# A change to a kernel

A Trainium2 kernel in raw Bass. Each change is traced through the code before it is run; then its result is given, and at the end why.

## The inputs

From the reference program:

~~~python
kernel_name = 'mk_decoder_preln_d2_seqx_r8_2b75ac'
~~~

The reference program's inputs, by name, type and shape:

~~~text
x: float32 [1, 1024, 128]
ctx_1024: float32 [1, 6404, 128]
L0_attn_Wq: float32 [128, 128]
L0_attn_bq: float32 [128]
L0_attn_Wk: float32 [128, 128]
L0_attn_bk: float32 [128]
L0_attn_Wv: float32 [128, 128]
L0_attn_bv: float32 [128]
L0_attn_Wfb: float32 [256, 128]
L0_attn_bfb: float32 [128]
L0_attn_Wo: float32 [128, 128]
L0_attn_bo: float32 [128]
L0_attn_g1: float32 [128]
L0_attn_b1: float32 [128]
L0_attn_g2: float32 [128]
L0_attn_b2: float32 [128]
L0_xattn_Wq: float32 [128, 128]
L0_xattn_bq: float32 [128]
L0_xattn_Wk: float32 [128, 128]
L0_xattn_bk: float32 [128]
L0_xattn_Wv: float32 [128, 128]
L0_xattn_bv: float32 [128]
L0_xattn_gamma: float32 [128]
L0_xattn_beta: float32 [128]
L0_ffn_w_freq_real: float32 [128, 128]
L0_ffn_w_freq_imag: float32 [128, 128]
L0_ffn_bias: float32 [128]
L1_attn_q_proj: float32 [128, 128]
L1_attn_k_proj: float32 [128, 128]
L1_attn_v_proj: float32 [128, 128]
L1_attn_o_proj: float32 [128, 128]
L1_xattn_W: float32 [128, 128]
L1_xattn_b: float32 [128]
L1_ffn_W1: float32 [8, 128, 512]
L1_ffn_b1: float32 [8, 512]
L1_ffn_W2: float32 [8, 512, 128]
L1_ffn_b2: float32 [8, 128]
L1_ffn_gate_W: float32 [128, 8]
L1_ffn_shared_W: float32 [128, 128]
L1_ffn_shared_b: float32 [128]
L1_ffn_gamma: float32 [128]
L1_ffn_beta: float32 [128]
~~~

## The kernel

This version passes the check below. Parts that the changes do not touch are left out, as marked.

~~~python
from contextlib import ExitStack
import concourse.bass as bass
from concourse import mybir
ALU = mybir.AluOpType
ACT = mybir.ActivationFunctionType
AX = mybir.AxisListType
F32 = mybir.dt.float32
F16 = mybir.dt.float16
BF16 = mybir.dt.bfloat16
P = 128
TOKENS = 1024
TT = TOKENS // P
HALF = 512
HT = HALF // P
CTX = 6404
KT = CTX // P
TAIL = CTX - KT * P
HEADS, HD = 16, 8
GROUPS = 4
HPG = HEADS // GROUPS
STRIP = 32
EXPERTS, HIDDEN = 8, 512
HC = HIDDEN // P
RING = 5
STEP = 2 * RING
MASKED = -1.0e30
SQ = ["ident", "L0_attn_Wq", "L0_attn_Wk", "L0_attn_Wv", "blocks", "wfb_f", "wfb_r", "L0_attn_Wo", "L0_xattn_Wq",
      "xwk_t", "L0_xattn_Wv", "wr", "wi", "cos", "sin", "nsin", "wqc_t", "wkc_t", "wvc_t", "woc_t", "w1x_t",
# ... lines 29 to 34 left out
def decoder_kernel(nc, a, out):
    with ExitStack() as ctx:
        def sb(name, shape, dt=F32):
            return ctx.enter_context(nc.sbuf_tensor(name, shape, dt))
        def sem(name):
            return ctx.enter_context(nc.semaphore(name))
        PS = ctx.enter_context(nc.psum_tensor("PS", [P, 8, HALF], F32))
        X = sb("X", [P, TT, P])
        XN = sb("XN", [P, TT, P])
        XT = sb("XT", [P, TOKENS])
        NAT = sb("NAT", [P, TT, P])
        BIG = sb("BIG", [P, (KT + 1) * HALF])
        CT = sb("CT", [P, 2, CTX], F16)
# ... lines 48 to 68 left out
        SQUARES = sb("SQUARES", [P, len(SQ), P])
        W = {n: SQUARES[:, k, :] for k, n in enumerate(SQ)}
        COLUMNS = sb("COLUMNS", [P, len(COLS)])
        C = {n: COLUMNS[:, k:k + 1] for k, n in enumerate(COLS)}
        ROWS_ALL = sb("ROWS_ALL", [P, len(ROWS), P])
        R = {n: ROWS_ALL[:, k, :] for k, n in enumerate(ROWS)}
# ... lines 75 to 88 left out
        ident = W["ident"]
        s_x, s_sq, s_late, s_vec, s_mask, s_ctx, s_out = (sem(n) for n in (
            "x_loaded", "early_squares_loaded", "late_squares_loaded", "vectors_loaded", "masks_loaded", "context_loaded", "out_stored"))
        s_const = sem("constants_set")
        s_stats, s_aggr, s_var, s_rstd, s_normed, s_turned, s_xt = (sem(n) for n in (
            "norm_stats", "norm_aggregated", "norm_variance", "norm_rstd", "norm_applied", "norm_turned", "norm_xt"))
        s_gained, s_gain_added = sem("norm_gained"), sem("norm_gain_added")
        s_ctx_turned, s_ctx_hi, s_ctx_lo, s_ctx_kept, s_idh = (sem(n) for n in (
            "context_turned", "context_high", "context_low", "context_kept", "fp16_identity"))
        calls = {"norm": 0}
        def norm_stage(src, dst, eps, scale=1.0, bias=0.0, turn=True, loaded=None, alongside=None,
# ... lines 100 to 108 left out
            with nc.Block() as block:
                @block.vector
                def _(dve):
                    if loaded is not None:
                        dve.wait_ge(loaded, 16)
                    def statistics(h):
                        for t in range(h * HT, (h + 1) * HT):
                            dve.bn_stats(ST[:, t, :], src[:, t, :]).then_inc(s_stats, 1)
# ... lines 117 to 120 left out
                        own = slice(h * HT, (h + 1) * HT)
                        dve.tensor_scalar(VE[:, own], MV[:, own, 1], eps, None, ALU.add).then_inc(s_var, 1)
                    def apply(h):
                        dve.wait_ge(s_rstd, 2 * n + h + 1)
                        for t in range(h * HT, (h + 1) * HT):
                            dve.tensor_scalar(dst[:, t, :], src[:, t, :], MV[:, t, 0:1], RS[:, t:t + 1],
                                              ALU.subtract, ALU.mult).then_inc(s_normed, 1)
                        if gain is not None:
                            own = slice(h * HT, (h + 1) * HT)
                            dve.wait_ge(s_normed, n * TT + (h + 1) * HT)
                            dve.tensor_tensor(dst[:, own, :], dst[:, own, :],
# ... lines 132 to 134 left out
                            dve.tensor_tensor(X[:, own, :], X[:, own, :], dst[:, own, :], ALU.add
# ... lines 136 to 141 left out
                def _(pool):
                    for h in range(2):
                        own = slice(h * HT, (h + 1) * HT)
# ... lines 145 to 150 left out
                if store:
                    @block.sync
                    def _(sp):
                        to = out[0].rearrange("(t p) d -> p t d", p=P)
                        for h in range(2):
                            sp.wait_ge(s_gain_added, 2 * gains + h + 1)
                            own = slice(h * HT, (h + 1) * HT)
                            sp.dma_start(to[:, own, :], X[:, own, :]).then_inc(s_out, 16)
# ... lines 159 to 162 left out
                if turn:
                    @block.tensor
                    def _(pe):
                        if with_pe is not None:
                            with_pe(pe)
                        for t in range(TT):
                            pe.wait_ge(s_normed, n * TT + t + 1)
                            pe.transpose(PS[:, t // HT, (t % HT) * P:(t % HT + 1) * P], dst[:, t, :],
                                         ident[:, :]).then_inc(s_turned, 1)
                    @block.scalar
                    def _(act):
                        if with_act is not None:
                            with_act(act)
                        for h in range(2):
                            act.wait_ge(s_turned, turns * TT + (h + 1) * HT)
                            act.activation(XT[:, h * HALF:(h + 1) * HALF], PS[:, h, :], ACT.Identity,
# ... lines 179 to 182 left out
        with nc.Block() as block:
# ... lines 184 to 192 left out
            def _(act):
                act.dma_start(COLUMNS[:, :], a["columns"]).then_inc(s_vec, 16)
                act.dma_start(ROWS_ALL[:, :, :].rearrange("p k d -> p (k d)"), a["rows"].partition_broadcast(P)
# ... lines 196 to 201 left out
        CTX_LOTS = (KT + 3) // 4 + 1
        def lot_of(b):
            if b == CTX_LOTS - 1:
                return VTAIL[:, :], VT16[:, :, :], TAIL, slice(KT * P, CTX)
            tiles = slice(4 * b, min(4 * b + 4, KT))
            return CN[:, tiles, :], CN16[:, :, tiles, :], P, slice(tiles.start * P, tiles.stop * P)
        def round_lots(act, lots):
            act.wait_ge(s_ctx, 32)
            for b in lots:
                whole, parts, _, _ = lot_of(b)
                high = parts[:, 0, :, :] if b < CTX_LOTS - 1 else parts[:, 0, :]
                act.activation(high, whole, ACT.Copy).then_inc(s_ctx_hi, 1)
        def rest_lots(pool, lots):
            for b in lots:
                whole, parts, _, _ = lot_of(b)
                high, low = ((parts[:, k, :, :] if b < CTX_LOTS - 1 else parts[:, k, :]) for k in range(2))
                pool.wait_ge(s_ctx_hi, b + 1)
                pool.tensor_tensor(low, whole, high, ALU.subtract).then_inc(s_ctx_lo, 1)
        def turned_bank(b):
            return PS[:, 5 + b % 3, :].bitcast(F16).rearrange("p (k q) -> p k q", k=2)
        def turn_lots(pe, lots):
            for b in lots:
                _, parts, rows, cols = lot_of(b)
                pe.wait_ge(s_ctx_lo, b + 1)
                if b >= 3:
                    pe.wait_ge(s_ctx_kept, b - 2)
                for k in range(2):
                    for t in range((cols.stop - cols.start + P - 1) // P):
                        src = parts[:, k, t, :] if b < CTX_LOTS - 1 else parts[:, k, :]
                        mm = pe.transpose(turned_bank(b)[:, k, t * P:t * P + rows], src, IDH[0:rows, 0:rows])
                mm.then_inc(s_ctx_turned, 1)
        def keep_lots(eng, lots, on_vector=False):
            for b in lots:
                cols = lot_of(b)[3]
                to, turned = CT[:, :, cols], turned_bank(b)[:, :, 0:cols.stop - cols.start]
                eng.wait_ge(s_ctx_turned, b + 1)
                if on_vector:
                    eng.tensor_copy(to, turned).then_inc(s_ctx_kept, 1)
                else:
                    eng.activation(to, turned, ACT.Copy).then_inc(s_ctx_kept, 1)
        def early_loads(sp):
            sp.wait_ge(s_sq, 16)
            sp.wait_ge(s_vec, 32)
        def late_loads(sp):
            sp.wait_ge(s_late, 16)
            sp.wait_ge(s_mask, 16)
        norm_stage(X, XN, 1e-5, turn=False, loaded=s_x, alongside=early_loads)
        norm_stage(XN, XN, 1e-6, scale=C["L0_attn_g1"][:, 0:1], bias=C["L0_attn_b1"][:, 0:1])
        PADW = TOKENS + 4
        CHUNKS = 3
        CW = (TOKENS + 2) // CHUNKS
        TW = CW // 3
        at = KT * P
        LQ, LK, LV = (work(at + i * PADW, PADW) for i in range(3))
        at += 3 * PADW
        PR = work(at, 3, TOKENS + 2)
        PV = work(at + 3 * (TOKENS + 2), 3, TOKENS + 2)
        at += 6 * (TOKENS + 2)
        LM = work(at, TOKENS + 2)
        LA = work(at + TOKENS + 2, TOKENS + 2)
        LRN = sb("LRN", [TW, CHUNKS, 3, HEADS])
        LRW = sb("LRW", [TW, CHUNKS, 3 * HEADS, HD])
        s_lrw, s_lp, s_lq, s_pad, s_prod, s_lsc, s_lmx, s_lsub, s_lexp, s_lsum, s_lst, s_lrc, s_lex, s_lpv, s_lpa, s_la, s_lz, s_lzc = (
            sem(n) for n in (
                "local_recip_repeated", "local_projected", "local_qkv", "local_padded", "local_products", "local_scores", "local_max",
                "local_shifted", "local_exp", "local_sums", "local_sums_turned", "local_recip", "local_recip_spread",
                "local_values", "local_values_added", "local_out", "local_joined", "local_join_copied"))
        HALVES = [(0, 0), (1, 0), (0, 1), (1, 1), (2, 0), (2, 1)]
        CENTRES = [slice(c * CW, (c + 1) * CW) for c in range(CHUNKS)]
        TURN_BANK = (6, 7, 1)
# ... lines 272 to 278 stand in the diff
            @block.tensor
            def _(pe):
                for k, (i, h) in enumerate(HALVES):
                    w = ("L0_attn_Wq", "L0_attn_Wk", "L0_attn_Wv")[i]
                    pe.matmul(PS[:, k, :], W[w], XT[:, h * HALF:(h + 1) * HALF], start=True,
                              stop=True).then_inc(s_lp, 1)
                def scores(c):
                    pe.wait_ge(s_lq, 3 if c == 0 else 6)
                    if c == 2:
                        pe.wait_ge(s_lsub, 1)
                    for j in range(3):
                        pe.wait_ge(s_prod, 3 * c + j + 1)
                        mm = pe.matmul(PS[:, 3 * (c % 2) + j, 0:CW], W["blocks"], PR[:, j, CENTRES[c]], start=True,
                                       stop=True)
                    mm.then_inc(s_lsc, 1)
                def turn_sums(c):
                    pe.wait_ge(s_lsum, 2 * c + 2)
                    for k in range(3):
                        mm = pe.matmul(PS[0:TW, TURN_BANK[c], k * HEADS:(k + 1) * HEADS],
                                       LM[:, c * CW + k * TW:c * CW + (k + 1) * TW], ident[:, 0:P:HD], start=True,
                                       stop=True)
                    mm.then_inc(s_lst, 1)
                def spread(c):
                    pe.wait_ge(s_lrw, c + 1)
                    for k in range(3):
                        mm = pe.matmul(PS[:, SPREAD_BANK[c], k * TW:(k + 1) * TW],
                                       LRW[:, c, k * HEADS:(k + 1) * HEADS, :].rearrange("p h d -> p (h d)"),
                                       ident[0:TW, 0:TW], start=True, stop=True)
                    mm.then_inc(s_lex, 1)
                def join(c):
                    pe.wait_ge(s_la, c + 1)
                    pe.wait_ge(s_lsub, 3)
                    for t in TILES_AT[c]:
                        o = PS[:, MIX_BANK[t // HT], (t % HT) * P:(t % HT + 1) * P]
                        pe.matmul(o, LA[:, t * P:(t + 1) * P], W["wfb_f"], start=True, stop=False)
                        pe.matmul(o, LA[:, t * P + 2:(t + 1) * P + 2], W["wfb_r"], start=False, stop=False)
                        pe.matmul(o, XT[:, t * P:(t + 1) * P], ident, start=False, stop=True).then_inc(s_lz, 1)
                scores(0)
                scores(1)
                scores(2)
                turn_sums(0)
                turn_sums(1)
                spread(0)
                turn_sums(2)
                spread(1)
                join(0)
                spread(2)
                join(1)
                join(2)
            @block.scalar
            def _(act):
                act.activation(IDH[:, :], ident, ACT.Copy).then_inc(s_idh, 1)
                for k, (i, h) in enumerate(HALVES):
                    v, b = ((LQ, "L0_attn_bq"), (LK, "L0_attn_bk"), (LV, "L0_attn_bv"))[i]
# ... lines 333 to 336 left out
                for c in range(CHUNKS):
# ... lines 338 to 340 left out
                    act.activation(PR[:, :, CENTRES[c]], PR[:, :, CENTRES[c]], ACT.Exp,
                                   scale=float(HD) ** -0.5).then_inc(s_lexp, 1)
                for c in range(CHUNKS):
                    act.wait_ge(s_lrc, c + 1)
                    act.activation(LRW[:, c, :, :], LRN[:, c, :, :].rearrange("p k h -> p (k h)").unsqueeze(2)
                                   .broadcast_to([TW, 3 * HEADS, HD]), ACT.Copy).then_inc(s_lrw, 1)
# ... lines 347 to 362 left out
            def _(dve):
# ... lines 364 to 384 left out
                def invert(c):
                    dve.wait_ge(s_lst, c + 1)
                    dve.reciprocal(LRN[:, c, :, :], PS[0:TW, TURN_BANK[c], 0:3 * HEADS].rearrange(
                        "p (k h) -> p k h", h=HEADS)).then_inc(s_lrc, 1)
# ... lines 389 to 425 left out
        s_fa, s_fac, s_fm, s_fmc = (sem(n) for n in ("mix_parts", "mix_parts_copied", "mix_matrix", "mix_matrix_copied"))
        def mixing_products(pe):
            pe.wait_ge(s_late, 16)
            pe.matmul(PS[:, 2, 0:P], W["wr"], W["cos"], start=True, stop=False)
            pe.matmul(PS[:, 2, 0:P], W["wi"], W["sin"], start=False, stop=True).then_inc(s_fa, 1)
            pe.matmul(PS[:, 3, 0:P], W["wi"], W["cos"], start=True, stop=False)
            pe.matmul(PS[:, 3, 0:P], W["wr"], W["nsin"], start=False, stop=True).then_inc(s_fa, 1)
            pe.wait_ge(s_fac, 2)
            pe.matmul(PS[:, 2, 0:P], AMT[:, 0, :], W["cos"], start=True, stop=False)
            pe.matmul(PS[:, 2, 0:P], AMT[:, 1, :], W["nsin"], start=False, stop=True).then_inc(s_fm, 1)
        def mixing_copies(act):
            for k in range(2):
                act.wait_ge(s_fa, k + 1)
                act.activation(AMT[:, k, :], PS[:, 2 + k, 0:P], ACT.Copy).then_inc(s_fac, 1)
            act.wait_ge(s_fm, 1)
            act.activation(MIX[:, :], PS[:, 2, 0:P], ACT.Copy, scale=1.0 / P).then_inc(s_fmc, 1)
        norm_stage(NAT, NAT, 1e-6, scale=C["L0_attn_g2"][:, 0:1], bias=C["L0_attn_b2"][:, 0:1], alongside=late_loads,
                   with_pe=lambda pe: (mixing_products(pe), turn_lots(pe, LOTS_TURNED[0])),
                   with_act=lambda act: (mixing_copies(act), keep_lots(act, LOTS_TURNED[0])))
        lin = {"n": 0}
        s_lin, s_linb, s_ling, s_linx, s_lwait = (sem(n) for n in ("linear_done", "linear_biased", "linear_gelu", "linear_added", "linear_weights"))
        def linear_stage(weight, bias_row, gelu, meanwhile=None, lots=()):
# ... lines 448 to 451 left out
            with nc.Block() as block:
# ... lines 453 to 455 left out
                def _(pe):
                    for t in range(TT):
                        pe.matmul(PS[:, t // HT, (t % HT) * P:(t % HT + 1) * P], XT[:, t * P:(t + 1) * P],
# ... lines 459 to 483 left out
        linear_stage(W["L0_attn_Wo"][:, :], R["L0_attn_bo"], True, lots=LOTS_TURNED[1])
        s_q, s_qs, s_qf, s_qh, s_ql, s_cb, s_cbs = (sem(n) for n in (
            "cross_q", "cross_q_biased", "cross_q_folded", "cross_q_high", "cross_q_low", "cross_key_bias", "cross_key_bias_kept"))
        s_sc, s_scc, s_mx, s_mxf, s_mt, s_mr, s_dg, s_mb = (sem(n) for n in (
            "cross_scores", "cross_scores_copied", "cross_max", "cross_max_joined", "cross_max_turned",
            "cross_max_rows", "cross_max_diagonal", "cross_max_spread"))
        s_sub, s_pr, s_pv, s_sv, s_sp, s_ot = (sem(n) for n in (
            "cross_shifted", "cross_probs", "cross_values", "cross_sum_vector", "cross_sum_pool", "cross_out_turned"))
        s_va, s_vb = sem("values_in_a"), sem("values_in_b")
        s_l, s_rl, s_on, s_of = sem("cross_sums"), sem("cross_sum_recip"), sem("cross_out"), sem("cross_finished")
# ... lines 494 to 496 left out
        def query_stage(w_query, query_bias, w_fold, key_bias, lots=()):
            n = xc["n"]
            with nc.Block() as block:
                @block.tensor
                def _(pe):
                    for h in range(2):
                        pe.matmul(PS[:, h, :], w_query, XT[:, h * HALF:(h + 1) * HALF], start=True,
# ... lines 504 to 513 left out
                def _(act):
# ... lines 515 to 518 left out
                    for h in range(2):
                        act.wait_ge(s_qf, 2 * n + h + 1)
                        act.activation(QH[:, h * HALF:(h + 1) * HALF], PS[:, 2 + h, :], ACT.Copy).then_inc(s_qh, 1)
# ... lines 522 to 537 left out
        def attend_stage(values_of, scores_of, meanwhile=None):
# ... lines 539 to 554 left out
            def in_steps(eng, part):
                for u in range(STEP):
                    part(0, u, True)
                with eng.Fori(1, STEPS) as i:
                    for u in range(STEP):
                        part(i, u, False)
            with nc.Block() as block:
                if meanwhile is not None:
                    block.gpsimd(meanwhile)
                if v is not None:
                    @block.sync
                    def _(sp):
                        lots = nv * 2 * STEPS
                        def lot(i, k, first):
                            if not first:
                                sp.wait_ge(s_pv, vbase + (i - 1) * STEP + (k + 1) * RING)
                            src = ctx_main[:, bass.ds(i * STEP + k * RING, RING), :]
                            sp.dma_start(VR[:, k * RING:(k + 1) * RING, :], src
# ... lines 573 to 579 left out
                def _(pe):
# ... lines 581 to 596 left out
                    def part(i, u, first):
# ... lines 598 to 601 left out
                    in_steps(pe, part)
# ... lines 603 to 633 left out
                def _(act):
# ... lines 635 to 638 left out
                    def keep(i, u):
# ... lines 640 to 644 left out
                        to = BIG[:, bass.ds(i * (STEP * HALF) + u * HALF, HALF)]
                        act.activation(to, PS[:, u % SCORE_BANKS, :], ACT.Copy).then_inc(s_scc, 1)
                    def part(i, u, first):
# ... lines 648 to 651 left out
                    in_steps(act, part)
# ... lines 653 to 655 left out
                    if s is not None:
# ... lines 657 to 662 left out
                        act.activation(tail_slot, PS[0:TAIL, 0, :], ACT.Copy).then_inc(s_scc, 1)
# ... lines 664 to 667 left out
                def _(dve):
# ... lines 669 to 689 left out
                    def part(i, u, first):
# ... lines 691 to 700 left out
                    in_steps(dve, part)
# ... lines 702 to 731 left out
                if v is not None:
                    @block.gpsimd
                    def _(pool):
                        def part(i, u, first):
# ... lines 736 to 745 left out
                        in_steps(pool, part)
# ... lines 747 to 754 left out
        def mix_stage(w_value, dst, base, meanwhile=None, loads=None):
            n = xc["n"]
            with nc.Block() as block:
# ... lines 758 to 767 left out
                def _(dve):
                    for t in range(TT):
                        dve.wait_ge(s_on, n * TT + (t // HT + 1) * HT)
                        dve.scalar_tensor_tensor(out=dst[:, t, :], in0=PS[:, t // HT, (t % HT) * P:(t % HT + 1) * P],
                                                 scalar=RL[:, t:t + 1], in1=base[:, t, :], op0=ALU.mult,
                                                 op1=ALU.add).then_inc(s_of, 1)
            xc["n"] += 1
        ROLES = ((0, 0), (0, 1), (1, 0), (0, 2), (2, 0), (1, 1))
        PAIRS_ALL = HEADS // 2
        HROWS = P // 2
        MAXROW = HD * len(ROLES)
        def work16(at, *shape):
            v = BIG[:, at:at + shape[0] * shape[1] // 2].bitcast(BF16)
            return v.rearrange("p (a b) -> p a b", b=shape[1])
        QS = work16(0, HEADS, TOKENS)
        KS = work16(8192, PAIRS_ALL, TOKENS)
        VA = work(12288, TT, HEADS, STRIP)
        PB = work(16384, 3 * HPG, HALF).rearrange("p (s i) q -> p s i q", i=HPG)
        QP = work16(16384, 3, TOKENS)
        KP = work16(17920, 3, TOKENS)
        AT3 = work(22528, GROUPS - 1, TOKENS)
        AT = [AT3[:, g, :] for g in range(GROUPS - 1)] + [OT[:, :]]
        RST = sb("RST", [P, 2, HALF])
        LOTS = 2 * GROUPS
        MXC = sb("MXC", [P, LOTS, HT, HPG, 2])
        MXN = sb("MXN", [P, HT, HPG])
        MXL = sb("MXL", [P, HT, HPG])
        MXP = sb("MXP", [P, HT, HPG, 3], BF16)
        MP = sb("MP", [3 * HPG, HALF], BF16)
        s_cq0, s_ck1, s_cv0 = (sem(n) for n in ("causal_q_cleared", "causal_k_ones", "causal_v_set"))
        TWO_ONES = 1.0 + 0x3F80 * 2.0 ** -23
        def clear_queries(pool, k):
            heads = slice(k * HEADS // 2, (k + 1) * HEADS // 2)
            pool.memset(QS[:, heads, :].bitcast(F32), 0.0).then_inc(s_cq0, 1)
        def ones_in_keys(pool, a):
            pool.memset(KS[HROWS * a + STRIP:HROWS * (a + 1), :, :].bitcast(F32), TWO_ONES).then_inc(s_ck1, 1)
        def ones_in_values(pool):
            pool.memset(VA, 0.0).then_inc(s_cv0, 1)
            pool.wait_ge(s_cv0, 1)
            pool.memset(VA[:, :, :, HD:HD + 1], 1.0).then_inc(s_cv0, 1)
        norm_stage(X, XN, 1e-5, with_pe=lambda pe: turn_lots(pe, LOTS_TURNED[2]),
                   with_act=lambda act: keep_lots(act, LOTS_TURNED[2]))
        def over_tokens(row):
            return row.unsqueeze(1).broadcast_to([P, TT, P])
        s_pb = sem("rows_added")
        def add_biases(pool):
            pool.tensor_tensor(XN[:, :, :], XN[:, :, :], over_tokens(R["L0_xattn_bv"]), ALU.add).then_inc(s_pb, 1)
            pool.tensor_tensor(X[:, :, :], X[:, :, :], over_tokens(R["L0_xattn_beta"]), ALU.add).then_inc(s_pb, 1)
        query_stage(W["L0_xattn_Wq"][:, :], C["L0_xattn_bq"][:, 0:1], W["xwk_t"][:, :], C["L0_xattn_bk"][:, 0:1],
                    lots=LOTS_TURNED[3])
        attend(add_biases)
        mix_stage(W["L0_xattn_Wv"], NAT, XN, meanwhile=ones_in_values)
        norm_stage(NAT, NAT, 1e-5, turn=False, gain=R["L0_xattn_gamma"], pool_after=lambda pool: clear_queries(pool, 0))
# ... lines 821 to 868 stand in the diff
                    dve.wait_ge(s_ch, u + 1)
                    if u >= 2:
                        dve.wait_ge(s_cl, u - 1)
                    dve.tensor_tensor(RST[:, u % 2, :], PS[:, u, :], parts(u)[0], ALU.subtract).then_inc(s_cr1, 1)
# ... lines 873 to 886 stand in the diff
                    dve.tensor_copy(VA[:, h * HT:(h + 1) * HT, :, 0:HD],
                                    PS[:, 4 + h, :].rearrange("p (t h d) -> p t h d", h=HEADS, d=HD)
# ... lines 889 to 895 stand in the diff
        s_c2, s_c2e, s_c2v, s_c2a = (sem(n) for n in ("causal_scores", "causal_probs", "causal_mixed", "causal_mix_kept"))
        SHORT_AT_END = 2
        LOT = ([(g, 0) for g in range(GROUPS - SHORT_AT_END)] + [(g, 1) for g in range(GROUPS)]
               + [(g, 0) for g in range(GROUPS - SHORT_AT_END, GROUPS)])
        TURN_AFTER = 6
        WHILE_TURNED = 10
        ITEMS, LAST_ROW = [], []
        for lot, (g, h) in enumerate(LOT):
            rows_of_lot = [("rows", lot, t, c, i) for t in range(h * HT, (h + 1) * HT) for c in range(h + 1)
                           for i in range(HPG)]
            if lot >= 1:
                rows_of_lot.insert(TURN_AFTER, ("turn", lot - 1))
# ... lines 908 to 913 stand in the diff
        END2 = START2[1:] + [N2]
        def columns(h, k):
            first = max(0, k * P - h * HALF)
            return first, HALF - first
        def row_width(t, c):
            return min(HALF, (t + 1) * P - c * HALF)
        def item_work(item):
            return 0 if item[0] == "turn" else row_width(item[2], item[3]) + 64
        def plan():
            turn_at = [ITEMS.index(("turn", lot)) + 1 for lot in range(LOTS)]
            ahead = turn_at[0] + WHILE_TURNED
            done, per_step = ahead, []
            for n in range(N2):
                quota = 0.0
                for lot in range(LOTS):
                    steps = START2[lot] - 2 - n
                    if turn_at[lot] > done:
                        need = sum(item_work(i) for i in ITEMS[done:turn_at[lot]])
                        mine = columns(LOT[STEPS2[n][0]][1], STEPS2[n][1])[1]
                        span = sum(columns(LOT[STEPS2[m][0]][1], STEPS2[m][1])[1] for m in range(n, n + max(steps, 1)))
                        quota = max(quota, need * mine / span)
                upto = done
                while upto < len(ITEMS) and quota > 0:
                    quota -= item_work(ITEMS[upto])
                    upto += 1
                if len(ITEMS) - upto == 1:
                    upto += 1
                per_step.append(range(done, upto))
                done = upto
            return ahead, per_step
        AHEAD, WITH_STEP = plan()
        BANK = [((4, 5, 7, 0, 1, 2, 3)[j % 7] if j < AHEAD else (4, 5, 7)[j % 3]) for j in range(len(ITEMS))]
        USER_BEFORE = [max([m for m in range(j) if BANK[m] == BANK[j]], default=None) for j in range(len(ITEMS))]
# ... lines 947 to 952 stand in the diff
                        pe.wait_ge(s_c1m, USER_BEFORE[j] + 1)
                    if item[0] == "turn":
                        pe.wait_ge(s_c1n, 3 * (item[1] + 1))
                        for t in range(HT):
                            mm = pe.matmul(PS[0:3 * HPG, b, t * P:(t + 1) * P],
                                           MXP[:, t, :, :].rearrange("p i k -> p (i k)"), IDB[:, :],
                                           start=True, stop=True)
                        mm.then_inc(s_c1, 1)
# ... lines 961 to 966 stand in the diff
                    pe.matmul(PS[:, b, 0:width], QS[:, g * HPG + i, t * P:(t + 1) * P],
                              KS[:, 2 * g + i // 2, c * HALF:c * HALF + width], start=not diagonal, stop=True,
                              skip_group_check=True).then_inc(s_c1, 1)
                def scores(n, pair):
                    lot, k = STEPS2[n]
                    g, h = LOT[lot]
                    first, width = columns(h, k)
                    diagonal = k * P >= h * HALF
                    if n >= 1:
                        pe.wait_ge(s_c2e, 2 * n + pair - 1)
                    b = 2 * pair
                    if diagonal:
                        for a in range(2):
                            pe.matmul(PS[:, b + a, 0:P], IDB[:, :], MASKT[:, :], start=True, stop=False,
                                      skip_group_check=True)
                    for a in range(2):
                        mm = pe.matmul(PS[:, b + a, 0:width], KS[:, 2 * g + pair, k * P:(k + 1) * P],
                                       QS[:, g * HPG + 2 * pair + a, h * HALF + first:(h + 1) * HALF],
                                       start=not diagonal, stop=True, skip_group_check=True)
                    mm.then_inc(s_c2, 1)
                def values(n):
                    lot, k = STEPS2[n]
                    g, h = LOT[lot]
                    first, width = columns(h, k)
                    if k == 0 and lot >= 1:
                        pe.wait_ge(s_c2a, lot)
                    pe.wait_ge(s_c2e, 2 * (n + 1))
                    for i in range(HPG):
                        mm = pe.matmul(PS[STRIP * i:STRIP * (i + 1), 6, first:HALF], VA[:, k, g * HPG + i, :],
# ... lines 996 to 1003 stand in the diff
                for n in range(N2):
                    lot, k = STEPS2[n]
                    if k == 0:
                        pe.wait_ge(s_c1q, 16 * HPG * (lot + 1))
                    mine = WITH_STEP[n]
                    scores(n, 0)
                    for j in mine[:len(mine) // 2]:
                        pass1(j)
                    scores(n, 1)
                    for j in mine[len(mine) // 2:]:
                        pass1(j)
                    if n >= 1:
                        values(n - 1)
                values(N2 - 1)
            @block.scalar
            def _(act):
                def keep(lot):
# ... lines 1021 to 1026 stand in the diff
                    for pair in range(2):
                        act.wait_ge(s_c2, 2 * n + pair + 1)
                        if n >= 3:
                            act.wait_ge(s_c2v, n - 2)
                        act.activation(PB[:, n % 3, 2 * pair:2 * pair + 2, 0:width],
                                       PS[:, 2 * pair:2 * pair + 2, 0:width], ACT.Exp,
                                       scale=float(HD) ** -0.5).then_inc(s_c2e, 1)
                    if k == 0 and lot >= 1:
                        keep(lot - 1)
                keep(LOTS - 1)
            @block.vector
            def _(dve):
                def join(lot):
                    dve.wait_ge(s_c1m, LAST_ROW[lot])
                    if lot >= 1:
                        dve.wait_ge(s_c1k, 3 * lot)
                    dve.tensor_tensor(MXL[:, :, :], MXC[:, lot, :, :, 0], MXC[:, lot, :, :, 1],
                                      ALU.max).then_inc(s_c1j, 1)
                for j, item in enumerate(ITEMS):
                    for lot in range(LOTS):
                        if LOT[lot][1] == 1 and j == LAST_ROW[lot] + 1:
                            join(lot)
                    dve.wait_ge(s_c1, j + 1)
                    if item[0] == "turn":
                        if item[1] >= 1:
                            dve.wait_ge(s_c1q, 16 * HPG * item[1])
                        dve.tensor_copy(MP[:, :], PS[0:3 * HPG, BANK[j], :]).then_inc(s_c1m, 1)
                        continue
                    _, lot, t, c, i = item
                    dve.tensor_reduce(MXC[:, lot, t % HT, i:i + 1, c], PS[:, BANK[j], 0:row_width(t, c)], AX.X,
                                      ALU.max).then_inc(s_c1m, 1)
            @block.gpsimd
            def _(pool):
                for lot, (g, h) in enumerate(LOT):
                    high, middle, low = (MXP[:, :, :, k] for k in range(3))
                    pool.wait_ge(s_c1m, LAST_ROW[lot])
                    if h == 1:
                        pool.wait_ge(s_c1j, sum(x[1] for x in LOT[:lot + 1]))
                        maxima = MXL[:, :, :]
                    else:
                        maxima = MXC[:, lot, :, :, 0]
                    pool.tensor_scalar(MXN[:, :, :], maxima, -1.0, None, ALU.mult).then_inc(s_c1k, 1)
                    if lot >= 1:
                        pool.wait_ge(s_c1m, ITEMS.index(("turn", lot - 1)) + 1)
                    pool.wait_ge(s_c1k, 3 * lot + 1)
                    pool.tensor_copy(high, MXN[:, :, :]).then_inc(s_c1n, 1)
                    pool.wait_ge(s_c1n, 3 * lot + 1)
                    pool.tensor_tensor(MXN[:, :, :], MXN[:, :, :], high, ALU.subtract).then_inc(s_c1k, 1)
                    pool.wait_ge(s_c1k, 3 * lot + 2)
                    pool.tensor_copy(middle, MXN[:, :, :]).then_inc(s_c1n, 1)
                    pool.wait_ge(s_c1n, 3 * lot + 2)
                    pool.tensor_tensor(MXN[:, :, :], MXN[:, :, :], middle, ALU.subtract).then_inc(s_c1k, 1)
                    pool.wait_ge(s_c1k, 3 * lot + 3)
                    pool.tensor_copy(low, MXN[:, :, :]).then_inc(s_c1n, 1)
# ... lines 1081 to 1083 left out
            def _(sp):
                for lot, (g, h) in enumerate(LOT):
                    sp.wait_ge(s_c1m, ITEMS.index(("turn", lot)) + 1)
                    if lot >= 1:
                        sp.wait_ge(s_c1q, 16 * HPG * lot)
                    for i in range(HPG):
                        row = HROWS * (i % 2) + MAXROW
                        sp.dma_start(QS[row:row + 3, g * HPG + i, h * HALF:(h + 1) * HALF],
                                     MP[3 * i:3 * (i + 1), :]).then_inc(s_c1q, 16)
        s_ct1, s_cr, s_ca, s_ct2, s_ca2, s_co, s_cx = (sem(n) for n in (
            "causal_turned", "causal_recip", "causal_divided", "causal_turned_back", "causal_turned_kept",
            "causal_out", "causal_added"))
        RN = sb("RN", [P, TT, HEADS])
        AN = work(16384, TT, P)
        ANT = work(17408, TOKENS)
        with nc.Block() as block:
            @block.tensor
            def _(pe):
# ... lines 1102 to 1111 left out
                for t in range(TT):
                    pe.wait_ge(s_ca2, t // HT + 1)
                    pe.matmul(PS[:, 6 + t // HT, (t % HT) * P:(t % HT + 1) * P], ANT[:, t * P:(t + 1) * P],
                              W["woc_t"][:, :], start=True, stop=True).then_inc(s_co, 1)
            @block.scalar
            def _(act):
                for h in range(2):
                    act.wait_ge(s_ct2, (h + 1) * HT)
                    act.activation(ANT[:, h * HALF:(h + 1) * HALF], PS[:, 4 + h, :], ACT.Copy).then_inc(s_ca2, 1)
            @block.vector
            def _(dve):
                for t in range(TT):
                    src = PS[:, t % 4, :].rearrange("p (h s) -> p h s", s=STRIP)
                    dve.wait_ge(s_ct1, t + 1)
                    dve.reciprocal(RN[:, t, :], src[:, :, HD]).then_inc(s_cr, 1)
                    dve.wait_ge(s_cr, t + 1)
                    dve.tensor_tensor(AN[:, t, :].rearrange("p (h d) -> p h d", d=HD), src[:, :, 0:HD],
                                      RN[:, t, :].unsqueeze(2).broadcast_to([P, HEADS, HD]),
# ... lines 1130 to 1136 left out
        RAW = work(5120, 2, 2, HIDDEN)
# ... lines 1138 to 1152 left out
        WH, WL = (half_words(at, 4 * HIDDEN).rearrange("p (s w h) -> p s w h", s=2, w=2) for at in (10816, 11840))
        HH, HL = (half_words(at, 2 * HC * HALF).rearrange("p (h c q) -> p h c q", h=2, c=HC) for at in (12864, 14912))
        s_wa, s_wb, s_ws, s_wh, s_wl, s_xh, s_xl = (sem(n) for n in (
# ... lines 1156 to 1165 left out
        def split_expert(pool, i, k, free=None):
# ... lines 1167 to 1169 left out
            raw, high, low = RAW[:, k, :, :], WH[:, k, :, :], WL[:, k, :, :]
# ... lines 1171 to 1177 left out
            pool.tensor_tensor(low, raw, high, ALU.subtract).then_inc(s_wl, 1)
        s_fs, s_sb, s_gw, s_b1, s_gl, s_gc, s_ge, s_ct, s_ctc, s_sg, s_b2 = (sem(n) for n in (
# ... lines 1180 to 1189 left out
        query_stage(W["w1x_t"][:, :], C["L1_xattn_b"][:, 0:1], W["L1_xattn_W"][:, :], C["L1_xattn_b"][:, 0:1])
# ... lines 1191 to 1193 left out
        s_ai, s_bc, s_hd, s_h, s_hg, s_hh, s_hl, s_y, s_acc = (sem(n) for n in (
# ... lines 1195 to 1199 left out
        with nc.Block() as block:
# ... lines 1201 to 1218 left out
            def _(pe):
# ... lines 1220 to 1231 left out
                def product(o, high, low, rhs_high, rhs_low, start, stop):
                    pe.matmul(o, high, rhs_high, start=start, stop=False)
                    pe.matmul(o, high, rhs_low, start=False, stop=False)
                    return pe.matmul(o, low, rhs_high, start=False, stop=stop)
                def hidden(i, k, first):
                    slot, h = k // 2, k % 2
                    half = slice(h * HALF, (h + 1) * HALF)
                    if h == 0:
                        pe.wait_ge(s_wl, i * 2 + slot + 1)
                    for c in range(HC):
                        if not (first and k == 0):
                            pe.wait_ge(s_hh, (i * UPP + k - 1) * HC + c + 1)
                        cols = slice(c * P, (c + 1) * P)
                        product(PS[:, c, :], WH[:, slot, 0, cols], WL[:, slot, 0, cols], XH[:, half], XL[:, half],
                                True, True).then_inc(s_h, 1)
                def output(i, k, early):
# ... lines 1248 to 1254 left out
                    for t in range(HT):
                        for c in range(HC):
                            cols, mine = slice(c * P, (c + 1) * P), slice(t * P, (t + 1) * P)
                            mm = product(PS[:, 4 + k % 2, mine], HH[:, h, c, mine], HL[:, h, c, mine],
                                         WH[:, slot, 1, cols], WL[:, slot, 1, cols], c == 0, c == HC - 1)
# ... lines 1260 to 1272 left out
                for t in range(TT):
                    mm = pe.matmul(PS[:, 7, t * EXPERTS:(t + 1) * EXPERTS], XT[:, t * P:(t + 1) * P], GW,
                                   start=True, stop=True)
                mm.then_inc(s_gl, 1)
                for t in range(TT):
                    mm = pe.matmul(PS[:, 4 + t // HT, (t % HT) * P:(t % HT + 1) * P], XT[:, t * P:(t + 1) * P],
                                   W["L1_ffn_shared_W"][:, :], start=True, stop=True)
# ... lines 1280 to 1287 left out
            def _(act):
                def step(i, first):
                    for k in range(UPP):
                        slot, h = k // 2, k % 2
                        if h == 0:
                            act.activation(B1S[:, slot, :], B1[:, bass.ds(i * (2 * HC) + slot * HC, HC)],
                                           ACT.Copy).then_inc(s_bc, 1)
# ... lines 1295 to 1305 left out
                for h in range(2):
                    half = slice(h * HALF, (h + 1) * HALF)
                    act.activation(XH[:, half], XT[:, half], ACT.Copy).then_inc(s_xh, 1)
# ... lines 1309 to 1317 left out
            def _(dve):
                def across(v):
                    return v.unsqueeze(2).broadcast_to([P, TT, EXPERTS])
                for h in range(2):
                    half = slice(h * HALF, (h + 1) * HALF)
                    dve.wait_ge(s_xh, h + 1)
                    dve.tensor_tensor(XL[:, half], XT[:, half], XH[:, half], ALU.subtract).then_inc(s_xl, 1)
# ... lines 1325 to 1377 left out
                def low(i, k):
                    h = k % 2
                    for c in range(HC):
                        dve.wait_ge(s_hh, (i * UPP + k) * HC + c + 1)
                        if c < DVE_ROUNDS:
                            dve.tensor_tensor(HL[:, h, c, :], HID[:, h, c, :], HH[:, h, c, :],
                                              ALU.subtract).then_inc(s_hl, 1)
                        else:
                            dve.tensor_copy(HH[:, h, c, :], HID[:, h, c, :]).then_inc(s_hd, 1)
                    for c in range(DVE_ROUNDS, HC):
                        dve.wait_ge(s_hd, (i * UPP + k) * (HC - DVE_ROUNDS) + c - DVE_ROUNDS + 1)
                        dve.tensor_tensor(HL[:, h, c, :], HID[:, h, c, :], HH[:, h, c, :],
                                          ALU.subtract).then_inc(s_hl, 1)
# ... lines 1391 to 1398 left out
                def step(i, first):
                    for k in range(UPP):
                        low(i, k)
# ... lines 1402 to 1414 left out
def kernel(**inputs):
# ... lines 1416 to 1423 left out
    for name, w in (("wqc_t", "L1_attn_q_proj"), ("wkc_t", "L1_attn_k_proj")):
        f[name] = f[w].reshape(HEADS // 2, 2, HD, P).transpose(1, 2, 0, 3).reshape(P, P).T
# ... lines 1426 to 1434 left out
    f["blocks"] = np.kron(np.eye(HEADS), np.ones((HD, HD))).astype(np.float32)
    f["wfb_f"], f["wfb_r"] = f["L0_attn_Wfb"][0:P], f["L0_attn_Wfb"][P:2 * P]
    f["wr"], f["wi"] = f["L0_ffn_w_freq_real"], f["L0_ffn_w_freq_imag"]
    f["bf_squares"] = np.stack([np.eye(P), np.where(k[None, :] > k[:, None], MASKED, 0.0),
                                np.where(k[:, None] > k[None, :], MASKED, 0.0)], axis=1).astype(bf16)
    f["squares"] = np.stack([f[n] for n in SQ], axis=1)
    f["columns"] = np.stack([f[n] for n in COLS], axis=1)
    f["rows"] = np.concatenate([f[n] for n in ROWS])
    e = np.arange(EXPERTS)
    f["lower"] = (e[None, :] < e[:, None]).astype(np.float32).reshape(-1)
    used = ("x", "ctx_1024", "squares", "bf_squares", "columns", "rows", "lower", "b1_cols", "L1_ffn_b2", "L1_ffn_gate_W",
# ... lines 1446 to 1456 left out
~~~

## The check

Each version is built for the chip and then run in the instruction-level simulator with its race detector on. The run must end, and the outputs must be finite and agree with the reference within bounds. A version can fail by a data race, a semaphore race, a deadlock, NaN or inf, wrong values, a read of memory that it has not written, or a refusal by the build. The simulator fills memory that was never written with NaN and refuses most reads of bytes that still belong to an earlier tile.

## Change 1, to the kernel above

~~~diff
--- before.py
+++ after.py
@@ -272,7 +272,7 @@
         SPREAD_BANK = (6, 7, 0)
         LOTS_ROUNDED = (range(0, 4), range(4, 8), range(8, CTX_LOTS))
         LOTS_SPLIT = (range(0, 3), range(3, CTX_LOTS))
-        LOTS_TURNED = (range(0, 4), range(4, 6), range(6, 10), range(10, CTX_LOTS))
+        LOTS_TURNED = (range(0, 2), range(2, 5), range(5, 9), range(9, CTX_LOTS))
         MIX_BANK = (4, 5)
         TILES_AT = [[t for t in range(TT) if c * CW < (t + 1) * P + 2 <= (c + 1) * CW] for c in range(CHUNKS)]
         with nc.Block() as block:
@@ -821,48 +821,53 @@
         norm_stage(X, XN, 1e-5, pool_after=lambda pool: clear_queries(pool, 1))
         linear_stage(MIX[:, :], R["L0_ffn_bias"], False, lambda pool: ones_in_keys(pool, 0))
         norm_stage(X, XN, 1e-5)
-        s_cp, s_ch, s_cr1, s_cm, s_cl, s_cv, s_cst, s_cst2 = (sem(n) for n in (
-            "causal_projected", "causal_high", "causal_rest", "causal_middle", "causal_low", "causal_values",
-            "causal_stacked", "causal_keys_high_stacked"))
+        POOL_ROLES, ACT_ROLES = (0, 2, 4), (1, 5, 3)
+        s_cst = [sem(f"causal_stacked_{h}") for h in range(2)]
+        s_cst2 = [sem(f"causal_keys_stacked_{h}") for h in range(2)]
+        s_cp, s_ch, s_cr1, s_cm, s_cl, s_cv = (sem(n) for n in (
+            "causal_projected", "causal_high", "causal_rest", "causal_middle", "causal_low", "causal_values"))
         with nc.Block() as block:
             def stack(eng, dst, src, side, roles, done, stacked):
                 if side:
                     eng.wait_ge(s_ck1, 2)
                 else:
                     eng.wait_ge(s_cq0, 2)
-                for r in roles:
-                    part = ROLES[r][side]
-                    eng.wait_ge(done[part][0], done[part][1])
-                    for a in range(2):
-                        row = HROWS * a + HD * r
-                        to = dst[row:row + HD, :, :] if side else dst[row:row + HD, a:HEADS:2, :]
-                        eng.dma_start(to, src[HROWS * a:HROWS * (a + 1), part, :]
-                                      ).then_inc(stacked, 16)
+                for h in range(2):
+                    half = slice(h * HALF, (h + 1) * HALF)
+                    for r in roles:
+                        part = ROLES[r][side]
+                        eng.wait_ge(done[part], 2 * h + side + 1)
+                        for a in range(2):
+                            row = HROWS * a + HD * r
+                            to = dst[row:row + HD, :, half] if side else dst[row:row + HD, a:HEADS:2, half]
+                            eng.dma_start(to, src[HROWS * a:HROWS * (a + 1), part, half]
+                                          ).then_inc(stacked[h], 16)
             @block.gpsimd
             def _(pool):
                 ones_in_keys(pool, 1)
-                stack(pool, KS, KP, 1, (0, 2, 4), ((s_ch, 4),), s_cst2)
+                stack(pool, KS, KP, 1, POOL_ROLES, (s_ch, s_cm, s_cl), s_cst2)
             @block.tensor
             def _(pe):
                 for u in range(4):
-                    w = W["wqc_t"] if u < 2 else W["wkc_t"]
-                    pe.matmul(PS[:, u, :], w[:, :], XT[:, (u % 2) * HALF:(u % 2 + 1) * HALF], start=True,
+                    w = W["wqc_t"] if u % 2 == 0 else W["wkc_t"]
+                    pe.matmul(PS[:, u, :], w, XT[:, (u // 2) * HALF:(u // 2 + 1) * HALF], start=True,
                               stop=True).then_inc(s_cp, 1)
                 for t in range(TT):
                     pe.matmul(PS[:, 4 + t // HT, (t % HT) * P:(t % HT + 1) * P], XT[:, t * P:(t + 1) * P],
                               W["wvc_t"][:, :], start=True, stop=True).then_inc(s_cp, 1)
             def parts(u):
-                cols = slice((u % 2) * HALF, (u % 2 + 1) * HALF)
-                return [(QP if u < 2 else KP)[:, k, cols] for k in range(3)]
+                cols = slice((u // 2) * HALF, (u // 2 + 1) * HALF)
+                return [(QP if u % 2 == 0 else KP)[:, k, cols] for k in range(3)]
             @block.scalar
             def _(act):
-                for u in range(4):
-                    act.wait_ge(s_cp, u + 1)
-                    act.activation(parts(u)[0], PS[:, u, :], ACT.Copy).then_inc(s_ch, 1)
-                for u in range(4):
-                    act.wait_ge(s_cr1, u + 1)
-                    act.activation(parts(u)[1], RST[:, u % 2, :], ACT.Copy).then_inc(s_cm, 1)
-                stack(act, KS, KP, 1, (1, 5, 3), ((s_ch, 4), (s_cm, 4), (s_cl, 4)), s_cst)
+                for h in range(2):
+                    for u in (2 * h, 2 * h + 1):
+                        act.wait_ge(s_cp, u + 1)
+                        act.activation(parts(u)[0], PS[:, u, :], ACT.Copy).then_inc(s_ch, 1)
+                    for u in (2 * h, 2 * h + 1):
+                        act.wait_ge(s_cr1, u + 1)
+                        act.activation(parts(u)[1], RST[:, u % 2, :], ACT.Copy).then_inc(s_cm, 1)
+                stack(act, KS, KP, 1, ACT_ROLES, (s_ch, s_cm, s_cl), s_cst)
             @block.vector
             def _(dve):
                 def rest(u):
@@ -873,14 +878,10 @@
                 def low(u):
                     dve.wait_ge(s_cm, u + 1)
                     dve.tensor_tensor(parts(u)[2], RST[:, u % 2, :], parts(u)[1], ALU.subtract).then_inc(s_cl, 1)
-                rest(0)
-                rest(1)
-                low(0)
-                rest(2)
-                low(1)
-                rest(3)
-                low(2)
-                low(3)
+                for h in range(2):
+                    for part_of in (rest, low):
+                        for u in (2 * h, 2 * h + 1):
+                            part_of(u)
                 dve.wait_ge(s_cv0, 2)
                 for h in range(2):
                     dve.wait_ge(s_cp, 4 + (h + 1) * HT)
@@ -889,7 +890,7 @@
                                     ).then_inc(s_cv, 1)
             @block.sync
             def _(sp):
-                stack(sp, QS, QP, 0, (0, 1, 3, 2, 5, 4), ((s_ch, 2), (s_cm, 2), (s_cl, 2)), s_cst)
+                stack(sp, QS, QP, 0, (0, 1, 3, 2, 5, 4), (s_ch, s_cm, s_cl), s_cst)
         s_c1, s_c1m, s_c1j, s_c1k, s_c1n, s_c1q = (sem(n) for n in (
             "causal_rows", "causal_rows_used", "causal_row_max_joined", "causal_max_rest", "causal_max_part",
             "causal_q_with_max"))
@@ -908,6 +909,7 @@
             ITEMS += rows_of_lot
             LAST_ROW.append(len(ITEMS))
         ITEMS.append(("turn", LOTS - 1))
+        FIRST_OF_HALF_1 = next(j for j, item in enumerate(ITEMS) if item[0] == "rows" and LOT[item[1]][1] == 1)
         STEPS2 = [(lot, k) for lot, (g, h) in enumerate(LOT) for k in range((h + 1) * HT)]
         N2 = len(STEPS2)
         START2 = [STEPS2.index((lot, 0)) for lot in range(LOTS)]
@@ -947,6 +949,9 @@
         with nc.Block() as block:
             @block.tensor
             def _(pe):
+                def wait_for_stacks(h):
+                    pe.wait_ge(s_cst[h], 16 * 2 * (len(ROLES) + len(ACT_ROLES)))
+                    pe.wait_ge(s_cst2[h], 16 * 2 * len(POOL_ROLES))
                 def pass1(j):
                     item, b = ITEMS[j], BANK[j]
                     if USER_BEFORE[j] is not None:
@@ -961,6 +966,8 @@
                         return
                     _, lot, t, c, i = item
                     g, width, diagonal = LOT[lot][0], row_width(t, c), c == t // HT
+                    if j == FIRST_OF_HALF_1:
+                        wait_for_stacks(1)
                     if diagonal:
                         pe.matmul(PS[:, b, width - P:width], IDB[:, :], MASKN[:, :], start=True, stop=False,
                                   skip_group_check=True)
@@ -996,8 +1003,7 @@
                                        PB[:, n % 3, i, 0:width], start=(k == 0),
                                        stop=(k == (h + 1) * HT - 1), skip_group_check=True)
                     mm.then_inc(s_c2v, 1)
-                pe.wait_ge(s_cst, 16 * 3 * len(ROLES))
-                pe.wait_ge(s_cst2, 16 * len(ROLES))
+                wait_for_stacks(0)
                 for j in range(AHEAD):
                     pass1(j)
                 pe.wait_ge(s_c1m, AHEAD)
@@ -1021,6 +1027,8 @@
                     g, h = LOT[lot]
                     act.wait_ge(s_c2v, END2[lot])
                     act.activation(AT[g][:, h * HALF:(h + 1) * HALF], PS[:, 6, :], ACT.Copy).then_inc(s_c2a, 1)
+                act.wait_ge(s_cst[1], 16 * 2 * (len(ROLES) + len(ACT_ROLES)))
+                act.wait_ge(s_cst2[1], 16 * 2 * len(POOL_ROLES))
                 for n in range(N2):
                     lot, k = STEPS2[n]
                     first, width = columns(LOT[lot][1], k)
~~~

### Trace

1. Hunks in order.
 - `LOTS_TURNED` is redrawn: which context lots are transposed in which of four stages (banks 5 to 7, `s_ctx_turned`, `s_ctx_kept`, CT).
 - The projection block: `u` now means (half, Q/K). `s_cst` and `s_cst2` become lists of two. Each stacking DMA is split by token half; `parts`, the ACT order and the DVE order follow.
 - DVE's eight calls become a loop.
 - The sync engine's `done` tuple changes form.
 - `FIRST_OF_HALF_1` is new.
 - `wait_for_stacks(h)` is new on PE.
 - `pass1` waits for half 1 at one item.
 - PE's start waits only for half 0.
 - ACT waits for half 1 before its loop.

2. Lots. KT = 50 and TAIL = 4, so CTX_LOTS = 53//4 + 1 = 14. The old stages held 0-3, 4-5, 6-9, 10-13; the new ones hold 0-1, 2-4, 5-8, 9-13. Every lot is covered once, in order. Lots 2, 3, 5 and 9 move one stage later and none moves earlier, so `pe.wait_ge(s_ctx_lo, b + 1)` is never asked sooner than before.

3. Can `pe.wait_ge(s_ctx_kept, b - 2)` stall? In the linear stage, lot 2 has no wait, lot 3 needs 1 and lot 4 needs 2; both were kept in the previous block. In the norm, lots 5, 6 and 7 need 3, 4 and 5, already there, and lot 8 needs 6, meaning lot 5, kept by ACT in the same block through `with_act`, ahead of ACT's own turns. In the query stage, lot 9 needs 7, lot 12 needs 10 (lot 9 kept) and lot 13 needs 11 (lot 10 kept). The old code also needed lot 10 kept inside this stage for lot 13. Where the query and linear stages place these calls is left out.

4. Banks. Linear lots 2, 3, 4 use banks 7, 5, 6, where 4 and 5 used 6 and 7, so bank 5 is new there. The printed matmuls of that stage write `PS[:, t // HT, ...]`, banks 0 and 1. The remaining query and linear lines are left out; the printed query lines use `PS[:, h, :]` and `PS[:, 2 + h, :]`, that is 0 to 3. Lot 12 already used bank 5 in the query stage, so lot 9 adds no bank there. No printed line conflicts.

5. New numbering of `u`. PE writes bank 0 = Q half 0, bank 1 = K half 0, bank 2 = Q half 1, bank 3 = K half 1: `w = W["wqc_t"] if u % 2 == 0`, with XT columns from `u // 2`. `parts(u)` picks QP or KP by `u % 2` and columns by `u // 2`. These agree. `w` without `[:, :]` is still a slice of SQUARES.

6. Do ACT and DVE advance? ACT: high 0, high 1, middle 0 (s_cr1 ≥ 1), middle 1 (≥ 2), high 2, high 3, middle 2, middle 3. DVE: rest 0, rest 1, low 0, low 1, rest 2, rest 3, low 2, low 3. Rest 0 and 1 need s_ch 1 and 2, which depend on PE only. Low 0 needs s_cm 1, after rest 0. Rest 2 needs s_ch 3, after ACT's middle 1, and s_cl ≥ 1, low 0 done. Rest 3 needs s_ch 4 and s_cl ≥ 2. Low 3 needs s_cm 4. There is no cycle.

7. RST has two slots. Rest 2 rewrites slot 0, read by middle 0 and low 0. `dve.wait_ge(s_cl, u - 1)` gives s_cl ≥ 1, and low 0 itself waited for s_cm ≥ 1, so both readers are done. Low u's read of rest u's result, on the same engine, is ordered through s_cr1, ACT's middle, then s_cm. DVE reads bank u only after ACT's s_ch for it, so the bank has one user at a time.

8. Stacking thresholds: `eng.wait_ge(done[part], 2 * h + side + 1)`. Q half 0 asks 1 (u = 0), K half 0 asks 2 (u = 1), Q half 1 asks 3 and K half 1 asks 4. Each of s_ch, s_cm and s_cl is raised by one engine in the order u = 0 to 3, so the count names the right piece. Pool roles 0, 2, 4 have K part 0, hence s_ch; ACT roles 1, 5 use s_cm and role 3 uses s_cl.

9. DMA shapes. Destination `dst[row:row+HD, a:HEADS:2, half]` is [8, 8, 512] and source is [64, 512]: 32768 elements each, no cast. For KS the eight pairs give the same. Partitions come from dim 0 on both sides, as the Trainium skill requires. Rows are 1 KiB; counts are far below the descriptor limit that it states. Roles have separate rows of 8, and the halves have separate columns, so no two stacking DMAs overlap. The memsets of KS and QS are covered by `s_ck1` ≥ 2 and `s_cq0` ≥ 2.

10. Completion counts. Per half, sync issues 6 roles × 2 = 12 and ACT 3 × 2 = 6, so s_cst[h] ends at 18 × 16 = 288; the wait is 16 × 2 × (6 + 3) = 288. Pool issues 6 per half, so s_cst2[h] ends at 96; the wait is 16 × 2 × 3 = 96. The skill says only the full count proves that DMAs sharing a semaphore have landed. Each wait here asks the whole total of its own half, so half 1's increments cannot fill half 0's count. A single shared semaphore would have had that defect.

11. Does PE touch half 1 too early? LOT begins (0,0), (1,0), (0,1). Lot 0 has 16 items; lot 1 has 16 plus the turn of lot 0 inserted at 6, index 22. AHEAD = 23 + 10 = 33, exactly items 0 to 32, all with t ≤ 3 and c = 0: QS columns below 512, KS columns 0 to width ≤ 512. Lot 2 starts at item 33, which is a rows item, so FIRST_OF_HALF_1 = 33. `pass1` runs j in ascending order, so `wait_for_stacks(1)` precedes every half-1 read in pass 1.

12. Pass 2. Lots 0 and 1 have h = 0, k = 0 to 3: KS columns up to 511 and QS half 0. Lot 2 is the first with h = 1; its `pe.wait_ge(s_c1q, 16 * HPG * (lot + 1))` needs its turn item, issued after item 33, so the stack wait has already passed. Half-1 DMAs may still write while PE reads half 0, but those bytes are disjoint.

13. The riskiest overlap: PB is at 16384 for 3 × 4 × 512 = 6144 bf16 elements, which is 3072 words, to 19456. QP is 16384 to 17920 and KP 17920 to 19456. A half-1 DMA still reading QP or KP while ACT writes PB would be a race. Half 0 is ordered by PE's wait, then s_c2, before the first Exp. Half 1 is ordered by the new `act.wait_ge(s_cst[1], ...)` and `act.wait_ge(s_cst2[1], ...)` before the loop, covering all three queues. AT3 starts at 22528, outside both. DVE and Pool in this block write MXC, MXL, MXN, MXP and MP, none of which lies there in the printed lines.

14. Could these waits hang? Their DMAs are issued in the previous block, with waits met there (step 6), and nothing in them depends on the scoring block. The sync engine's later DMAs write QS rows 48 to 50 and 112 to 114, outside the stacked rows 0 to 47 and 64 to 111.

15. Values: same terms, same roles, only split by columns. Two added semaphores keep the printed total below the 256 on the core, of which some are reserved.

16. Weighing: no fault is found in printed lines. The riskiest new access is ACT's Exp into PB over QP and KP, closed by ACT's two waits on half 1. Residual doubt lies in the left-out placement of lots in the linear and query stages. The forecast is a pass.

Verdict before the run: it passes the check (chance of passing: 88 in 100).

### Result

The version passed the check.

## Why change 1 passed

A near version failed with a data race:

~~~text
RaceCondition: Single-core race (core 0)
WRITE(BIG) without proper synchronization with prior op READ(BIG) that updates causal_stacked_1 to 96, but this WRITE only waited on causal_stacked_1 >= 0. The prior op is SDMA packets on HWDGE queue of SP (qSPDynamicHW) engines 0,1,2,3,4,5,6,7 (#42 on engine 0).
Prior Instruction I-3710 :  SP DMACopy wait:S[causal_high]>=3 out=[dt.bfloat16@BIG_set+1253888:[[52224, 8], [2048, 8], [1, 512]]] in=[dt.bfloat16@BIG_set+33280:[[52224, 64], [1, 1], [1, 512]]] queue=qSPDynamicHW mode=Copy oob_is_err=True cce_op=AluOpType.bypass single_packet=False ant_dge_precooked=False  update:S[causal_stacked_1]+=16
[cut]
~~~

From that version to this one:

~~~diff
--- before.py
+++ after.py
@@ -1028,4 +1028,6 @@
                     act.wait_ge(s_c2v, END2[lot])
                     act.activation(AT[g][:, h * HALF:(h + 1) * HALF], PS[:, 6, :], ACT.Copy).then_inc(s_c2a, 1)
+                act.wait_ge(s_cst[1], 16 * 2 * (len(ROLES) + len(ACT_ROLES)))
+                act.wait_ge(s_cst2[1], 16 * 2 * len(POOL_ROLES))
                 for n in range(N2):
                     lot, k = STEPS2[n]
~~~

The weakest place is `PB`, at words 16384 to 19456 of `BIG`, over `QP` (16384 to 17920) and `KP` (17920 to 19456). Without ACT's two new waits, stacking DMAs of half 1 could still be reading `QP` and `KP` when ACT's first Exp writes `PB[:, 0, ...]`.

In the kernel before, PE's two full waits ahead of all scores ordered every stacking DMA before `s_c2`, hence before Exp. Now PE starts after `wait_for_stacks(0)` and meets half 1 only at item 33, behind `scores(0, 0)`. So the `s_c2` count that the first Exp waits for orders half 0, but not all of half 1. ACT's waits on `s_cst[1]` and `s_cst2[1]` at their full counts, 288 and 96, order half 1. The Trainium skill says that only the full count shows that DMAs sharing a semaphore have landed.

The near version lacks just these two waits. Its message shows an SP DMA updating `causal_stacked_1` and waiting for `causal_high` >= 3. Its source offset is 33280 bf16 elements, 32768 + 512: `QP` part 0, half 1. A later write to `BIG` "only waited on causal_stacked_1 >= 0". The writer's name is cut; ACT's first Exp is likely, since slot 0 of `PB` covers those bytes. The deciding rule, an engine's write over bytes that a DMA still reads must wait for that DMA's completion, is the one that the message applies; the overlap comes from the code.

The trace in hindsight. The forecast was right. Step 13 decided it: it found `PB` over `QP` and `KP` and closed half 1 with ACT's own waits, the lines the near version lacks. Step 11 is only loosely worded: "all with t ≤ 3 and c = 0" holds for the 32 rows items, while item 22, which the step itself places, is `("turn", 0)` and has no t or c; AHEAD = 33 and FIRST_OF_HALF_1 = 33 stand. Steps 3 and 4 rested partly on left-out lines of the linear and query stages, and step 15 on a semaphore total not fully printed; the pass settles those for the checker only. Chip behaviour was not run.

To carry over. When one full wait is split so that an engine may start after the first half, list every engine that writes over the transfers' source buffer and check that each is ordered after the second half's full count, not only the engine that reads the destination.
